# A change to a kernel

A Trainium2 kernel in raw Bass. Each change is traced through the code before it is run; then its result is given, and at the end why.

## The inputs

From the reference program:

~~~python
kernel_name = 'mk_macaron_d1_jaxref_r8_4e8ae1'
~~~

The reference program's inputs, by name, type and shape:

~~~text
L0_attn_x: float32 [4, 512, 128]
L0_attn_in_proj_w: float32 [512, 128]
L0_attn_conv_w: float32 [256, 1, 4]
L0_attn_conv_b: float32 [256]
L0_attn_x_proj_w: float32 [40, 256]
L0_attn_dt_proj_w: float32 [256, 8]
L0_attn_dt_proj_b: float32 [256]
L0_attn_A_log: float32 [256, 16]
L0_attn_D: float32 [256]
L0_attn_out_proj_w: float32 [128, 256]
L0_ffn_gate_w: float32 [8, 128]
L0_ffn_w1: float32 [8, 512, 128]
L0_ffn_w2: float32 [8, 128, 512]
L0_ffn_w3: float32 [8, 512, 128]
~~~

## The kernel

This version passes the check below. Parts that the changes do not touch are left out, as marked.

~~~python
from contextlib import ExitStack
import concourse.bass as bass
from concourse import mybir
B, L, H = 4, 512, 128
TILES = L // 128
F, E = 512, 8
FC = F // 128
DI, DS, DC, DR = 256, 16, 4, 8
DH = DI // 128
LN_EPS = 1e-5
JITTER = 2 * 0.01
BC_ROWS = 96
RING_A = 4
STATE_POSITIONS = 2.0
POOL_CHUNKS = (0, 1, 2, 3)
RING_Q = 4
RING_H = 5
def schedule():
    between = {}
    def put(at, *steps):
        between.setdefault(int(at), []).extend(steps)
    def gates(kind, b, at):
        put(at, ("stats", kind, b))
        put(at + 1, ("norm", kind, b))
        put(at + 3, ("turn", kind, b))
        put(at + 4, ("gate", kind, b))
        put(at + 6, ("weigh", kind, b))
        put(at + 8, ("gate_turn", kind, b))
    put(0, ("gate", "in", 0))
    put(2, ("weigh", "in", 0))
    put(4, ("gate_turn", "in", 0))
    for b in range(1, B):
        gates("in", b, 12 * b)
    def mixer(b, at, free):
        put(at, ("post", 1, b), ("stats", "mid", b))
        put(at + 1, ("norm", "mid", b))
        put(at + 3, ("turn", "mid", b))
        at = max(at + 4, free - 1)
        put(at, ("in_proj", b, 0))
        put(at + 1, ("in_proj", b, 1), ("conv", b))
        put(at + 2, ("in_proj", b, 2))
        put(at + 3, ("conv_silu", b), ("in_proj", b, 3))
        put(at + 4, ("x_dbl", b))
        put(at + 5, ("dt_proj", b, 0))
        put(at + 6, ("dt_proj", b, 1))
        put(at + 7, ("sp_one", b))
        put(at + 8, ("softplus", b))
        at += 9
        put(at, ("decays", b, 0))
        put(at, ("drive", b, 0))
        at += 1
        for s in range(DS):
            x = at + s * STATE_POSITIONS
            if s % 2 == 0 and s + 2 < DS:
                put(x + 1, ("decays", b, s // 2 + 1))
            put(x, ("scan", b, s, 0))
            put(x + STATE_POSITIONS / 3, ("scan", b, s, 1))
            if s + 1 < DS:
                put(x + 2 * STATE_POSITIONS / 3, ("drive", b, s + 1))
            put(x + 2 * STATE_POSITIONS / 3, ("read", b, s))
        at = int(at + DS * STATE_POSITIONS) + 1
        put(at, ("out_proj", b))
        gates("out", b, at)
        return at, at + 9
    steps, jobs = [("stats", "in", 0), ("norm", "in", 0), ("split", 0), ("turn", "in", 0)], []
    left = {1: [(1, b, e) for b in range(B) for e in range(E)],
            2: [(2, b, e) for b in range(B) for e in range(E)]}
    at, free, ready = 0, 0, {}
    owed = []
    def pay(n):
        for _ in range(min(n, len(owed))):
            steps.append(owed.pop(0))
    while left[1] or left[2]:
        k = len(jobs)
        can = left[2] and ready.get(left[2][0][1], 10 ** 9) <= at
# ... lines 76 to 79 left out
        else:
            pay(FC + 1)
            for p in sorted(p for p in between if p <= at):
                steps += between.pop(p)
            at += 1
            continue
        jobs.append(job)
        for f in range(FC):
            if job[:2] == (1, 0) and f == 0 and job[2] + 1 < E:
                steps.append(("split", job[2] + 1))
            steps.append(("up", k, f))
            pay(2 if f == 2 else 1)
            for p in sorted(p for p in between if p <= at):
                steps += between.pop(p)
            at += 1
        owed += [("down", k, 0), ("down", k, 1), ("spread", k), ("down", k, 2), ("down", k, 3)]
        if job[2] == E - 1:
            if job[0] == 1:
                free, ready[job[1]] = mixer(job[1], at + FC, free)
            else:
                put(at + FC, ("post", 2, job[1]))
    pay(FC + 1)
    for p in sorted(between):
        steps += between[p]
    return steps, jobs
def macaron_kernel(nc: bass.Bass, x, w13, w2, gate, in_proj, vecs, a_log, x_proj, dt_proj, out_proj,
                   ident, pick, rank, out):
    fp32, fp32r, bf16 = mybir.dt.float32, mybir.dt.float32r, mybir.dt.bfloat16
    ALU, ACT, AX = mybir.AluOpType, mybir.ActivationFunctionType, mybir.AxisListType
    STEPS, JOBS = schedule()
    SCRATCH_STAGES = ("turn", "gate", "gate_turn", "spread", "post", "in_proj", "x_dbl", "dt_proj",
                      "out_proj")
    USE, NORM, GATE, HALVED = {}, {}, {}, {}
    for step in STEPS:
        if step[0] in SCRATCH_STAGES:
# ... lines 115 to 121 left out
    LAST_JOB = {(ffn, b): k for k, (ffn, b, e) in enumerate(JOBS)}
    ADDS = [sum(1 for j in JOBS[:k + 1] if j[2]) for k in range(len(JOBS))]
    POSTS = [s for s in STEPS if s[0] == "post"]
    ctx = ExitStack()
    with ctx:
        def sb(name, shape, dt=fp32):
            return ctx.enter_context(nc.sbuf_tensor(name, shape, dt))
        def bank(name, shape=(128, 512), dt=fp32):
            return ctx.enter_context(nc.psum_tensor(name, list(shape), dt))
        def sem(name):
            return ctx.enter_context(nc.semaphore(name))
# ... lines 133 to 139 left out
        vec = sb("vec", [128, DH, DC + 3])
# ... lines 141 to 147 left out
        pick_bf = sb("pick_bf", [128, 40], bf16)
# ... lines 149 to 151 left out
        stats = sb("stats", [128, TILES, 6])
# ... lines 153 to 160 left out
        spread = sb("spread", [128, 2, L])
        scaled = sb("scaled", [128, 2, L])
        ysum = sb("ysum", [128, 2, L])
        GT = TILES
# ... lines 165 to 175 left out
        xs = sb("xs", [128, DH, DC - 1 + L])
# ... lines 177 to 181 left out
        drive = sb("drive", [128, DH, L])
        state = sb("state", [128, DH, L])
        prod = sb("prod", [128, 2, DH, L])
        decay = sb("decay", [128, RING_A, DH * L])
        bc = sb("bc", [BC_ROWS, L], bf16)
        staged = decay
        dt_relu, sp_exp, sp_one, sp_ln = drive, state, prod[:, 0], prod[:, 1]
        tanh_u = state
        bc_rest = prod[0:BC_ROWS, 0, 0, :]
        dt_low = prod[0:DR, 0, 1, :]
        bc_mid = prod[:, 1, 0, :].bitcast(bf16)[0:BC_ROWS, 0:L]
        ps_a = [bank(f"ps_a{i}") for i in range(2)]
        ps_b = [bank(f"ps_b{i}") for i in range(2)]
        ps_down = bank("ps_down")
        ps_B = bank("ps_B")
        ps_C = bank("ps_C")
        scratch = bank("scratch")
# ... lines 199 to 214 left out
        scratch_read = sem("scratch_read")
# ... lines 216 to 228 left out
        conv_done = sem("conv_done")
        tanh_u_done = sem("tanh_u_done")
        u_done = sem("u_done")
        tanh_z = sem("tanh_z")
        dt_low_done = sem("dt_low_done")
        bc_hi_done = sem("bc_hi_done")
        bc_done = sem("bc_done")
        sp_exp_done = sem("sp_exp_done")
# ... lines 237 to 239 left out
        mamba_set = sem("mamba_set")
        decay_done = sem("decay_done")
        B_done = sem("B_done")
        drive_done = sem("drive_done")
        scan_done = sem("scan_done")
        C_done = sem("C_done")
        prod_done = sem("prod_done")
        y_added = sem("y_added")
        gated = sem("gated")
        dve_chain = sem("dve_chain")
        pool_chain = sem("pool_chain")
        EARLY, LATE = 4, 6
        block = ctx.enter_context(nc.Block())
        def rows(name, b):
            return res[:, b * TILES:(b + 1) * TILES, :]
        def tile(ap, j):
            return ap[:, j * 128:(j + 1) * 128]
        def pool_chunks(n):
            return sum(1 for g in range(n % FC) if g in POOL_CHUNKS) + n // FC * len(POOL_CHUNKS)
        def h_is_done(engine, g):
            if g % FC in POOL_CHUNKS:
                engine.wait_ge(h_pool_done, pool_chunks(g + 1))
            else:
                engine.wait_ge(h_dve_done, g + 1 - pool_chunks(g + 1))
# ... lines 264 to 267 left out
            def load_w13(e):
                if e >= RING_A:
                    sp.wait_ge(w_lo_done, e - RING_A + 1)
                sp.dma_start(staged[:, e % RING_A, :], w13[:, e, :]).then_inc(w13_in[e % RING_A], 16)
# ... lines 272 to 294 left out
            def stats_(kind, b):
                n = NORM["norm", kind, b]
                pool.wait_ge(norm_stats, n + 1)
                nc.gpsimd.tensor_scalar(rstd[:, n % 2, :], mv[:, n % 2, :, 1], LN_EPS, None, ALU.add).then_inc(pool_chain, 1)
                chain[0] += 1
                pool.wait_ge(pool_chain, chain[0])
                nc.gpsimd.tensor_tensor(rstd[:, n % 2, :], rstd[:, n % 2, :], mhalf[:, :], ALU.pow).then_inc(norm_rstd, 1)
            def up(k, f):
                if f not in POOL_CHUNKS:
                    return
                g = k * FC + f
                pool.wait_ge(b_copied, pool_chunks(g + 1))
                pool.wait_ge(q_done, g + 1)
                nc.gpsimd.tensor_tensor(h[:, g % RING_H, :], h[:, g % RING_H, :], act[:, g % RING_Q, :],
                                        ALU.mult).then_inc(h_pool_done, 1)
            def down(k, f):
                ffn, b, e = JOBS[k]
                if f < FC - 1 or e == 0:
                    return
                n = ADDS[k]
                pool.wait_ge(scaled_done, k + 1)
                if n > 1:
                    pool.wait_ge(added, n - 1)
                nc.gpsimd.tensor_tensor(ysum[:, ffn - 1, :], ysum[:, ffn - 1, :], scaled[:, n % 2, :],
                                        ALU.add).then_inc(added, 1)
            def read(b, s):
                n = b * DS + s
                pool.wait_ge(prod_done, n + 1)
                if n:
                    pool.wait_ge(y_added, n)
                nc.gpsimd.tensor_tensor(y[:, :, :], y[:, :, :], prod[:, n % 2], ALU.add).then_inc(y_added, 1)
# ... lines 326 to 330 left out
        def _(sc):
# ... lines 332 to 338 left out
            def split(e):
                sc.wait_ge(w13_in[e % RING_A], 16 * (e // RING_A + 1))
                nc.scalar.activation(w13_hi[:, e, :], staged[:, e % RING_A, :], ACT.Copy).then_inc(w_hi_done, 1)
                if e == 1:
                    sc.wait_ge(late_in, 16 * LATE)
                    nc.scalar.activation(a_neg[:, :, :], a_neg[:, :, :], ACT.Exp).then_inc(a_exp, 1)
            def turn(kind, b):
                n = USE["turn", kind, b]
                sc.wait_ge(scratch_ready, n + 1)
                if kind == "mid":
                    nc.scalar.activation(xm[:, :], scratch[:, :], ACT.Copy).then_inc(scratch_read, 1)
                else:
                    nc.scalar.activation(x_hi[:, b, :], scratch[:, :], ACT.Copy).then_inc(x_hi_done, 1)
            def gate(kind, b):
                n = GATE["gate", kind, b]
                t = TILES
                sc.wait_ge(gate_gap, n + 1)
                nc.scalar.activation(expo[:, :, 0:t, :], gap[:, :, 0:t, :], ACT.Exp, scale=-1.0).then_inc(gate_exp, 1)
            def gate_turn(kind, b):
                sc.wait_ge(scratch_ready, USE["gate_turn", kind, b] + 1)
                nc.scalar.activation(wt[:, b, :], scratch_bf[0:3 * E, 0:L], ACT.Copy).then_inc(scratch_read, 1)
            def up(k, f):
                g = k * FC + f
                sc.wait_ge(up_done, g + 1)
                if g >= RING_Q:
                    h_is_done(sc, g - RING_Q)
                nc.scalar.activation(act[:, g % RING_Q, :], ps_a[g % 2][:, :], ACT.Tanh, scale=0.5).then_inc(act_done, 1)
                if f in POOL_CHUNKS:
                    if g >= RING_H:
                        sc.wait_ge(down_done, g - RING_H + 1)
                    nc.scalar.activation(h[:, g % RING_H, :], ps_b[g % 2][:, :], ACT.Copy).then_inc(b_copied, 1)
            def spread_(k):
                sc.wait_ge(scratch_ready, USE["spread", k] + 1)
                if k >= 2:
                    sc.wait_ge(scaled_done, k - 1)
                nc.scalar.activation(spread[:, k % 2, :], scratch[:, :], ACT.Copy).then_inc(scratch_read, 1)
            def in_proj_(b, i):
                sc.wait_ge(scratch_ready, USE["in_proj", b, i] + 1)
                if i < DH:
                    if b:
                        sc.wait_ge(conv_done, DH * b)
                    nc.scalar.activation(xs[:, i, DC - 1:], scratch[:, :], ACT.Copy).then_inc(scratch_read, 1)
                else:
                    if b:
                        sc.wait_ge(gated, b)
                    nc.scalar.activation(silu_z[:, i - DH, :], scratch[:, :], ACT.Tanh, scale=0.5).then_inc(tanh_z, 1)
            def conv_(b):
                if b:
                    sc.wait_ge(prod_done, DS * b)
                for i in range(DH):
                    sc.wait_ge(conv_done, DH * b + i + 1)
                    nc.scalar.activation(tanh_u[:, i, :], u[:, i, :], ACT.Tanh, scale=0.5).then_inc(tanh_u_done, 1)
            def x_dbl(b):
                sc.wait_ge(scratch_ready, USE["x_dbl", b] + 1)
                if b:
                    sc.wait_ge(y_added, DS * b)
                nc.scalar.activation(dt_low[:, :], scratch[BC_ROWS:BC_ROWS + DR, :], ACT.Copy, scale=0.5).then_inc(dt_low_done, 1)
                if b:
                    sc.wait_ge(B_done, DS * b)
                    sc.wait_ge(C_done, DS * b)
                nc.scalar.activation(bc[:, :], scratch[0:BC_ROWS, :], ACT.Copy, scale=0.5).then_inc(bc_hi_done, 1)
            def dt_proj_(b, i):
                sc.wait_ge(scratch_ready, USE["dt_proj", b, i] + 1)
                bias = vec[:, i, DC + 1:DC + 2]
                nc.scalar.activation(dt_relu[:, i, :], scratch[:, :], ACT.Relu, bias=bias)
                if i:
                    sc.wait_ge(u_done, DH * (b + 1))
                nc.scalar.activation(sp_exp[:, i, :], scratch[:, :], ACT.Abs, bias=bias).then_inc(scratch_read, 1)
                if i == DH - 1:
                    sc.wait_ge(scratch_read, USE["dt_proj", b, i] + 1)
                    nc.scalar.activation(sp_exp[:, :, :], sp_exp[:, :, :], ACT.Exp, scale=-1.0).then_inc(sp_exp_done, 1)
            def sp_one_(b):
                sc.wait_ge(sp_one_done, b + 1)
                nc.scalar.activation(sp_ln, sp_one, ACT.Ln).then_inc(sp_ln_done, 1)
            def decays(b, w):
                sc.wait_ge(dt_done, b + 1)
                if b == 0 and w == 0:
                    sc.wait_ge(w_lo_done, E)
                    sc.wait_ge(a_neg_done, 1)
                for s in (2 * w, 2 * w + 1):
                    n = b * DS + s
                    if n >= RING_A:
                        sc.wait_ge(scan_done, DH * (n - RING_A + 1))
                    for i in range(DH):
                        nc.scalar.activation(decay[:, n % RING_A, i * L:(i + 1) * L], dt[:, i, :], ACT.Exp,
                                             scale=a_neg[:, i, s:s + 1]).then_inc(decay_done, 1)
            stages = {"split": split, "turn": turn, "gate": gate, "gate_turn": gate_turn, "up": up,
                      "spread": spread_, "in_proj": in_proj_, "conv": conv_, "x_dbl": x_dbl,
                      "dt_proj": dt_proj_, "sp_one": sp_one_, "decays": decays}
            for stage, *which in STEPS:
# ... lines 429 to 431 left out
        def _(pe):
            pe.wait_ge(consts_cast, 1)
            def begin(*step):
                n = USE[step]
                if n:
                    pe.wait_ge(scratch_read, n)
                return n
            def turn(kind, b):
                begin("turn", kind, b)
                pe.wait_ge(norm_done, NORM["norm", kind, b] + 1)
                rows_ = xm[:, :].rearrange("p (t h) -> p t h", h=H) if kind == "mid" else normed
                for j in range(TILES):
                    last = nc.tensor.transpose(tile(scratch, j), rows_[:, j, :], eye[:, :])
                last.then_inc(scratch_ready, 1)
            def gate_(kind, b):
                begin("gate", kind, b)
                for j in range(TILES):
                    for n, (xx, gg) in enumerate(((x_hi, gate_hi), (x_hi, gate_lo), (x_lo, gate_hi))):
                        last = nc.tensor.matmul(scratch[:, j * E:(j + 1) * E], tile(xx[:, b, :], j), gg[:, :],
                                                start=(n == 0), stop=(n == 2))
                last.then_inc(scratch_ready, 1)
            def gate_turn(kind, b):
                begin("gate_turn", kind, b)
                pe.wait_ge(gate_done, GATE["gate", kind, b] + 1)
                for j in range(TILES):
                    last = nc.tensor.transpose(tile(scratch_bf[0:3 * E, :], j),
                                               wparts[:, j, :, :].rearrange("p c e -> p (c e)"), eye_bf[:, :])
                last.then_inc(scratch_ready, 1)
# ... lines 460 to 478 left out
            def spread_(k):
                ffn, b, e = JOBS[k]
                begin("spread", k)
                nc.tensor.matmul(scratch[:, :], pick_bf[0:3 * E, 32 + e:33 + e].broadcast_to([3 * E, 128]),
                                 wt[:, b, :], start=True, stop=True).then_inc(scratch_ready, 1)
            def down(k, f):
                ffn, b, e = JOBS[k]
                g = k * FC + f
                if f == 0:
                    if (ffn, b) == (1, 0):
                        pe.wait_ge(w2_in[e], 16)
                    if k:
                        pe.wait_ge(scaled_done, k)
                h_is_done(pe, g)
                nc.tensor.matmul(ps_down[:, :], w2_sb[:, e, f, :], h[:, g % RING_H, :],
                                 start=(f == 0), stop=(f == FC - 1)).then_inc(down_done, 1)
            def post(ffn, b):
                begin("post", ffn, b)
                pe.wait_ge(added, ADDS[LAST_JOB[ffn, b]])
                for j in range(TILES):
                    last = nc.tensor.transpose(tile(scratch, j), tile(ysum[:, ffn - 1, :], j), eye[:, :])
                last.then_inc(scratch_ready, 1)
            def in_proj_(b, i):
                begin("in_proj", b, i)
                if b == 0 and i == 0:
                    pe.wait_ge(late_in, 16 * LATE)
                nc.tensor.matmul(scratch[:, :], tile(in_w, i), xm[:, :], start=True, stop=True).then_inc(scratch_ready, 1)
            def x_dbl(b):
                begin("x_dbl", b)
                pe.wait_ge(u_done, DH * (b + 1))
                for i in range(DH):
                    last = nc.tensor.matmul(scratch[0:BC_ROWS + DR, :], x_w[:, i, :], u[:, i, :],
                                            start=(i == 0), stop=(i == DH - 1))
                last.then_inc(scratch_ready, 1)
            def dt_proj_(b, i):
                begin("dt_proj", b, i)
                pe.wait_ge(dt_low_done, b + 1)
                nc.tensor.matmul(scratch[:, :], tile(dt_w, i), dt_low[:, :], start=True, stop=True)\
                    .then_inc(scratch_ready, 1)
            def drive_(b, s):
                n = b * DS + s
                pe.wait_ge(bc_done, b + 1)
                if n:
                    pe.wait_ge(drive_done, n)
                nc.tensor.matmul(ps_B[:, :], pick_bf[0:BC_ROWS, s:s + 1].broadcast_to([BC_ROWS, 128]), bc[:, :],
                                 start=True, stop=True).then_inc(B_done, 1)
            def read(b, s):
                n = b * DS + s
                if n:
                    pe.wait_ge(prod_done, n)
                nc.tensor.matmul(ps_C[:, :], pick_bf[0:BC_ROWS, DS + s:DS + s + 1].broadcast_to([BC_ROWS, 128]),
                                 bc[:, :], start=True, stop=True).then_inc(C_done, 1)
            def out_proj_(b):
                begin("out_proj", b)
                pe.wait_ge(gated, b + 1)
                for j in range(TILES):
                    for i in range(DH):
                        last = nc.tensor.matmul(tile(scratch, j), tile(y[:, i, :], j), out_w[:, i, :],
                                                start=(i == 0), stop=(i == DH - 1))
                last.then_inc(scratch_ready, 1)
            stages = {"turn": turn, "gate": gate_, "gate_turn": gate_turn, "up": up, "spread": spread_,
                      "down": down, "post": post, "in_proj": in_proj_, "x_dbl": x_dbl, "dt_proj": dt_proj_,
                      "drive": drive_, "read": read, "out_proj": out_proj_}
            for stage, *which in STEPS:
                if stage in stages:
                    stages[stage](*which)
        @block.vector
        def _(dve):
            chain = [0]
            def then(instruction):
                chain[0] += 1
                instruction.then_inc(dve_chain, 1)
                dve.wait_ge(dve_chain, chain[0])
            TT, TS, STT = nc.vector.tensor_tensor, nc.vector.tensor_scalar, nc.vector.scalar_tensor_tensor
# ... lines 553 to 558 left out
            def split(e):
                dve.wait_ge(w_hi_done, e + 1)
                TT(w13_lo[:, e, :], staged[:, e % RING_A, :], w13_hi[:, e, :].bitcast(fp32),
                   ALU.subtract).then_inc(w_lo_done, 1)
                if e == 1:
                    dve.wait_ge(a_exp, 1)
                    TS(a_neg[:, :, :], a_neg[:, :, :], -1.0, None, ALU.mult).then_inc(a_neg_done, 1)
# ... lines 566 to 578 left out
            def norm(kind, b):
# ... lines 580 to 586 left out
                else:
# ... lines 588 to 590 left out
                    if at:
                        dve.wait_ge(scratch_ready, USE[("turn",) + tuple(others[at - 1])] + 1)
                for j in range(TILES):
                    last = TS(dst[:, j, :], xx[:, j, :], mv[:, n % 2, j, 0:1], rstd[:, n % 2, j:j + 1], ALU.subtract, ALU.mult)
                last.then_inc(norm_done, 1)
            def turn(kind, b):
                if kind == "mid":
                    return
                dve.wait_ge(x_hi_done, HALVED["turn", kind, b] + 1)
                TT(x_lo[:, b, :], scratch[:, :], x_hi[:, b, :].bitcast(fp32), ALU.subtract).then_inc(scratch_read, 1)
            def gate_(kind, b):
                n = GATE["gate", kind, b]
                use = USE["gate", kind, b]
                t = TILES
                def each(ap):
                    return ap.unsqueeze(2).broadcast_to([128, t, E])
                sco, siz, tmp, fst = score[:, 0:t, :], keep[:, 1, 0:t, :], gtmp[:, 0:t, :], first[:, 0:t]
                rnk = rank_sb[:, :].unsqueeze(1).broadcast_to([128, t, E])
                dve.wait_ge(scratch_ready, use + 1)
                nc.vector.tensor_copy(sco.rearrange("p t e -> p (t e)"), scratch[:, 0:t * E]).then_inc(scratch_read, 1)
                dve.wait_ge(scratch_read, use + 1)
                STT(siz, sco, -1.0, sco, ALU.mult, ALU.max)
                for i in range(2):
                    m, ht = top[:, i, 0:t], hot[:, i, 0:t, :]
                    src = sco if i == 0 else tmp
                    then(nc.vector.tensor_reduce(m, src, AX.X, ALU.max))
                    TT(gap[:, i, 0:t, :], each(m), sco, ALU.subtract)
                    then(TT(ht, src, each(m), ALU.is_equal))
                    then(TT(ht, ht, rnk, ALU.mult))
                    then(nc.vector.tensor_reduce(fst, ht, AX.X, ALU.max))
                    then(TT(ht, ht, each(fst), ALU.is_equal))
                    if i == 0:
                        then(STT(tmp, ht, -3.0e38, sco, ALU.mult, ALU.add))
                TT(keep[:, 0, 0:t, :], siz, each(top[:, 0, 0:t]), ALU.max)
                last = TT(keep[:, 1, 0:t, :], siz, each(top[:, 1, 0:t]), ALU.max)
                then(last)
                for i in range(2):
                    last = STT(keep[:, i, 0:t, :], keep[:, i, 0:t, :], JITTER, gap[:, i, 0:t, :], ALU.mult, ALU.is_ge)
                then(last)
                for i in range(2):
                    last = TS(gap[:, i, 0:t, :], gap[:, i, 0:t, :], 0.0, None, ALU.max)
                last.then_inc(gate_gap, 1)
                then(TT(keep[:, 1, 0:t, :], keep[:, 1, 0:t, :], hot[:, 0, 0:t, :], ALU.subtract))
# ... lines 634 to 636 left out
                def each(ap):
                    return ap.unsqueeze(2).broadcast_to([128, t, E])
# ... lines 639 to 660 left out
            def up(k, f):
                g = k * FC + f
                dve.wait_ge(act_done, g + 1)
                STT(act[:, g % RING_Q, :], act[:, g % RING_Q, :], 1.0, ps_a[g % 2][:, :], ALU.add, ALU.mult).then_inc(q_done, 1)
                if f in POOL_CHUNKS:
                    return
                if g >= RING_H:
                    dve.wait_ge(down_done, g - RING_H + 1)
                dve.wait_ge(q_done, g + 1)
                TT(h[:, g % RING_H, :], act[:, g % RING_Q, :], ps_b[g % 2][:, :], ALU.mult).then_inc(h_dve_done, 1)
            def down(k, f):
# ... lines 672 to 676 left out
                if e == 0:
                    dst = ysum[:, ffn - 1, :]
                    if b:
                        dve.wait_ge(scratch_ready, USE["post", ffn, b - 1] + 1)
                else:
                    n = ADDS[k]
                    dst = scaled[:, n % 2, :]
                    if n > 2:
                        dve.wait_ge(added, n - 2)
                TT(dst, ps_down[:, :], spread[:, k % 2, :], ALU.mult).then_inc(scaled_done, 1)
            def post(ffn, b):
                dve.wait_ge(scratch_ready, USE["post", ffn, b] + 1)
                xx = rows(res, b).rearrange("p t h -> p (t h)")
                STT(xx, scratch[:, :], 0.25, xx, ALU.mult, ALU.add).then_inc(scratch_read, 1)
            def conv_(b):
                if b:
                    dve.wait_ge(mamba_set, b)
                dve.wait_ge(scratch_read, USE["in_proj", b, DH - 1] + 1)
                for c in range(DC):
                    for i in range(DH):
                        src, tap = xs[:, i, c:c + L], vec[:, i, c:c + 1]
                        if c == 0:
                            last = TS(u[:, i, :], src, tap, vec[:, i, DC:DC + 1], ALU.mult, ALU.add)
                        else:
                            last = STT(u[:, i, :], src, tap, u[:, i, :], ALU.mult, ALU.add)
                        if c == DC - 1:
                            last.then_inc(conv_done, 1)
                    if c < DC - 1:
                        then(last)
            def conv_silu(b):
                for i in range(DH):
                    dve.wait_ge(tanh_u_done, DH * b + i + 1)
                    STT(u[:, i, :], tanh_u[:, i, :], 1.0, u[:, i, :], ALU.add, ALU.mult).then_inc(u_done, 1)
            def in_proj_(b, i):
                if i >= DH:
                    dve.wait_ge(tanh_z, DH * b + i - DH + 1)
                    STT(silu_z[:, i - DH, :], silu_z[:, i - DH, :], 1.0, scratch[:, :], ALU.add,
                        ALU.mult).then_inc(scratch_read, 1)
            def x_dbl(b):
                dve.wait_ge(bc_hi_done, b + 1)
                use = USE["x_dbl", b]
                if b:
                    dve.wait_ge(y_added, DS * b)
                STT(bc_rest[:, :], scratch[0:BC_ROWS, :], 0.5, bc[:, :], ALU.mult, ALU.subtract).then_inc(scratch_read, 1)
                dve.wait_ge(scratch_read, use + 1)
                then(nc.vector.tensor_copy(bc_mid[:, :], bc_rest[:, :]))
                nc.vector.tensor_copy(bc[32:64, :], bc_mid[32:64, :])
                TT(bc[64:96, :], bc_rest[64:96, :], bc_mid[64:96, :], ALU.subtract).then_inc(bc_done, 1)
            def sp_one_(b):
                dve.wait_ge(sp_exp_done, b + 1)
                TS(sp_one, sp_exp[:, :, :], 1.0, None, ALU.add).then_inc(sp_one_done, 1)
            def softplus(b):
                dve.wait_ge(sp_one_done, b + 1)
                STT(sp_exp[:, :, :], sp_one, -1.0, sp_exp[:, :, :], ALU.add, ALU.subtract)
                dve.wait_ge(sp_ln_done, b + 1)
                then(STT(sp_ln, sp_one, 1.0, sp_ln, ALU.is_gt, ALU.mult))
                then(TT(sp_exp[:, :, :], sp_ln, sp_exp[:, :, :], ALU.subtract))
                if b:
                    dve.wait_ge(decay_done, DH * DS * b)
                TT(dt[:, :, :], dt_relu[:, :, :], sp_exp[:, :, :], ALU.add).then_inc(dt_done, 1)
                for i in range(DH):
                    TS(y[:, i, :], u[:, i, :], vec[:, i, DC + 2:DC + 3], 0.5, ALU.mult, ALU.mult)
                dve.wait_ge(dt_done, b + 1)
                STT(dtu[:, :, :], dt[:, :, :], 0.5, u[:, :, :], ALU.mult, ALU.mult).then_inc(mamba_set, 1)
            def drive_(b, s):
                n = b * DS + s
                dve.wait_ge(B_done, n + 1)
                if s == 0:
                    dve.wait_ge(mamba_set, b + 1)
                else:
                    dve.wait_ge(scan_done, DH * n)
                TT(drive[:, :, :], dtu[:, :, :], ps_B[:, :].unsqueeze(1).broadcast_to([128, DH, L]),
                   ALU.mult).then_inc(drive_done, 1)
            def scan(b, s, i):
                n = b * DS + s
                dve.wait_ge(decay_done, DH * n + i + 1)
                dve.wait_ge(drive_done, n + 1)
                if n:
                    dve.wait_ge(prod_done, n)
                nc.vector.tensor_tensor_scan(state[:, i, :], decay[:, n % RING_A, i * L:(i + 1) * L], drive[:, i, :],
                                             0.0, ALU.mult, ALU.add).then_inc(scan_done, 1)
            def read(b, s):
                n = b * DS + s
                dve.wait_ge(C_done, n + 1)
                dve.wait_ge(scan_done, DH * (n + 1))
                if n >= 2:
                    dve.wait_ge(y_added, n - 1)
                TT(prod[:, n % 2], state[:, :, :], ps_C[:, :].unsqueeze(1).broadcast_to([128, DH, L]),
                   ALU.mult).then_inc(prod_done, 1)
            def out_proj_(b):
                dve.wait_ge(y_added, DS * (b + 1))
                STT(y[:, :, :], y[:, :, :], 0.5, silu_z[:, :, :], ALU.mult, ALU.mult).then_inc(gated, 1)
                dve.wait_ge(scratch_ready, USE["out_proj", b] + 1)
                xx = rows(res, b).rearrange("p t h -> p (t h)")
                TT(xx, scratch[:, :], xx, ALU.add).then_inc(scratch_read, 1)
            stages = {"split": split, "stats": stats_, "norm": norm, "turn": turn, "gate": gate_,
                      "weigh": weigh, "up": up, "down": down,
                      "post": post, "in_proj": in_proj_, "conv": conv_, "conv_silu": conv_silu, "x_dbl": x_dbl,
                      "sp_one": sp_one_, "softplus": softplus, "drive": drive_, "scan": scan, "read": read, "out_proj": out_proj_}
            for stage, *which in STEPS:
                if stage in stages:
                    stages[stage](*which)
def kernel(L0_attn_x, L0_attn_in_proj_w, L0_attn_conv_w, L0_attn_conv_b, L0_attn_x_proj_w, L0_attn_dt_proj_w,
# ... lines 780 to 784 left out
    def halves(a):
        a = np.asarray(a)
        return a.reshape(DH, 128, -1).transpose(1, 0, 2)
# ... lines 788 to 794 left out
    arrays = {
# ... lines 796 to 808 left out
        "rank": np.tile(np.arange(E, 0, -1, dtype=np.float32), (128, 1)),
# ... lines 810 to 812 left out
    args = [nc.dram_tensor(name, a.shape, mybir.dt.from_np(a.dtype), kind="ExternalInput").ap()
            for name, a in arrays.items()]
    out = nc.dram_tensor("out", (B * L, H), mybir.dt.float32, kind="ExternalOutput").ap()
# ... lines 816 to 819 left out
~~~

## The check

Each version is built for the chip and then run in the instruction-level simulator with its race detector on. The run must end, and the outputs must be finite and agree with the reference within bounds. A version can fail by a data race, a semaphore race, a deadlock, NaN or inf, wrong values, a read of memory that it has not written, or a refusal by the build. The simulator fills memory that was never written with NaN and refuses most reads of bytes that still belong to an earlier tile.

## Change 1, to the kernel above

~~~diff
--- before.py
+++ after.py
@@ -12,6 +12,9 @@
 BC_ROWS = 96
 RING_A = 4
 STATE_POSITIONS = 2.0
+NORM_LAG, POST_LAG, READY_LAG = 2, 1, 4
+SCRATCH_STAGES = ("turn", "gate", "gate_turn", "spread", "post", "in_proj", "x_dbl", "dt_proj", "out_proj")
+READ_LATER = ("turn", "gate", "post", "in_proj", "x_dbl", "out_proj")
 POOL_CHUNKS = (0, 1, 2, 3)
 RING_Q = 4
 RING_H = 5
@@ -21,55 +24,71 @@
         between.setdefault(int(at), []).extend(steps)
     def gates(kind, b, at):
         put(at, ("stats", kind, b))
-        put(at + 1, ("norm", kind, b))
-        put(at + 3, ("turn", kind, b))
-        put(at + 4, ("gate", kind, b))
-        put(at + 6, ("weigh", kind, b))
-        put(at + 8, ("gate_turn", kind, b))
+        put(at + NORM_LAG, ("norm", kind, b))
+        put(at + NORM_LAG + 1, ("turn", kind, b))
+        put(at + NORM_LAG + 3, ("gate", kind, b))
+        put(at + NORM_LAG + 6, ("weigh", kind, b))
+        put(at + NORM_LAG + 8, ("gate_turn", kind, b))
     put(0, ("gate", "in", 0))
     put(2, ("weigh", "in", 0))
     put(4, ("gate_turn", "in", 0))
     for b in range(1, B):
         gates("in", b, 12 * b)
     def mixer(b, at, free):
-        put(at, ("post", 1, b), ("stats", "mid", b))
-        put(at + 1, ("norm", "mid", b))
-        put(at + 3, ("turn", "mid", b))
-        at = max(at + 4, free - 1)
+        at += POST_LAG
+        put(at, ("post", 1, b))
+        put(at + 1, ("stats", "mid", b))
+        put(at + 1 + NORM_LAG, ("norm", "mid", b))
+        put(at + 2 + NORM_LAG, ("turn", "mid", b))
+        at += 3 + NORM_LAG
         put(at, ("in_proj", b, 0))
-        put(at + 1, ("in_proj", b, 1), ("conv", b))
-        put(at + 2, ("in_proj", b, 2))
-        put(at + 3, ("conv_silu", b), ("in_proj", b, 3))
-        put(at + 4, ("x_dbl", b))
-        put(at + 5, ("dt_proj", b, 0))
-        put(at + 6, ("dt_proj", b, 1))
-        put(at + 7, ("sp_one", b))
-        put(at + 8, ("softplus", b))
-        at += 9
-        put(at, ("decays", b, 0))
-        put(at, ("drive", b, 0))
-        at += 1
+        put(at + 1, ("in_proj", b, 1))
+        put(at + 2, ("conv", b, 0))
+        put(at + 3, ("conv", b, 1))
+        put(at + 5, ("conv_silu", b))
+        put(at + 6, ("x_dbl", b))
+        at = max(at + 8, free + 1)
+        put(at, ("dt_proj", b, 0))
+        put(at + 1, ("dt_proj", b, 1))
+        put(at + 2, ("sp_one", b))
+        put(at + 3, ("sp_rest", b))
+        put(at + 4, ("sp_sum", b), ("decays", b, 0), ("B", b, 0), ("mamba_set", b))
+        put(at + 5, ("drive", b, 0), ("B", b, 1))
+        put(at + 8, ("in_proj", b, 2))
+        put(at + 9, ("in_proj", b, 3))
+        at += 6
         for s in range(DS):
             x = at + s * STATE_POSITIONS
             if s % 2 == 0 and s + 2 < DS:
                 put(x + 1, ("decays", b, s // 2 + 1))
-            put(x, ("scan", b, s, 0))
+            put(x, ("C", b, s), ("scan", b, s, 0))
             put(x + STATE_POSITIONS / 3, ("scan", b, s, 1))
             if s + 1 < DS:
                 put(x + 2 * STATE_POSITIONS / 3, ("drive", b, s + 1))
+            if s + 2 < DS:
+                put(x + 2 * STATE_POSITIONS / 3, ("B", b, s + 2))
             put(x + 2 * STATE_POSITIONS / 3, ("read", b, s))
-        at = int(at + DS * STATE_POSITIONS) + 1
-        put(at, ("out_proj", b))
-        gates("out", b, at)
-        return at, at + 9
-    steps, jobs = [("stats", "in", 0), ("norm", "in", 0), ("split", 0), ("turn", "in", 0)], []
+        at = int(at + DS * STATE_POSITIONS)
+        put(at + 1, ("gate_y", b))
+        put(at + 2, ("out_proj", b))
+        gates("out", b, at + 3)
+        return at, at + 3 + NORM_LAG + READY_LAG
+    steps, jobs, late = [], [], []
     left = {1: [(1, b, e) for b in range(B) for e in range(E)],
             2: [(2, b, e) for b in range(B) for e in range(E)]}
     at, free, ready = 0, 0, {}
     owed = []
+    def emit(*new):
+        for step in new:
+            if late and step[0] in SCRATCH_STAGES:
+                steps.append(late.pop())
+            steps.append(step)
+            if step[0] in READ_LATER and step[:2] != ("turn", "mid"):
+                late.append(("read_" + step[0],) + step[1:])
     def pay(n):
         for _ in range(min(n, len(owed))):
-            steps.append(owed.pop(0))
+            emit(owed.pop(0))
+    emit(("stats", "in", 0), ("norm", "in", 0), ("split", 0), ("turn", "in", 0))
     while left[1] or left[2]:
         k = len(jobs)
         can = left[2] and ready.get(left[2][0][1], 10 ** 9) <= at
@@ -80,35 +99,39 @@
         else:
             pay(FC + 1)
             for p in sorted(p for p in between if p <= at):
-                steps += between.pop(p)
+                emit(*between.pop(p))
             at += 1
             continue
         jobs.append(job)
         for f in range(FC):
             if job[:2] == (1, 0) and f == 0 and job[2] + 1 < E:
-                steps.append(("split", job[2] + 1))
-            steps.append(("up", k, f))
+                emit(("split", job[2] + 1))
+            if (job[0], job[1], f) == (1, 0, 0) or job[2] == 0 and f == 0:
+                while late:
+                    steps.append(late.pop())
+            emit(("up", k, f))
+            while late:
+                steps.append(late.pop())
             pay(2 if f == 2 else 1)
             for p in sorted(p for p in between if p <= at):
-                steps += between.pop(p)
+                emit(*between.pop(p))
             at += 1
         owed += [("down", k, 0), ("down", k, 1), ("spread", k), ("down", k, 2), ("down", k, 3)]
         if job[2] == E - 1:
             if job[0] == 1:
                 free, ready[job[1]] = mixer(job[1], at + FC, free)
             else:
-                put(at + FC, ("post", 2, job[1]))
+                put(at + FC + POST_LAG, ("post", 2, job[1]))
     pay(FC + 1)
     for p in sorted(between):
-        steps += between[p]
+        emit(*between[p])
+    steps += late
     return steps, jobs
 def macaron_kernel(nc: bass.Bass, x, w13, w2, gate, in_proj, vecs, a_log, x_proj, dt_proj, out_proj,
                    ident, pick, rank, out):
     fp32, fp32r, bf16 = mybir.dt.float32, mybir.dt.float32r, mybir.dt.bfloat16
     ALU, ACT, AX = mybir.AluOpType, mybir.ActivationFunctionType, mybir.AxisListType
     STEPS, JOBS = schedule()
-    SCRATCH_STAGES = ("turn", "gate", "gate_turn", "spread", "post", "in_proj", "x_dbl", "dt_proj",
-                      "out_proj")
     USE, NORM, GATE, HALVED = {}, {}, {}, {}
     for step in STEPS:
         if step[0] in SCRATCH_STAGES:
@@ -183,13 +206,12 @@
         state = sb("state", [128, DH, L])
         prod = sb("prod", [128, 2, DH, L])
         decay = sb("decay", [128, RING_A, DH * L])
-        bc = sb("bc", [BC_ROWS, L], bf16)
+        bc = sb("bc", [BC_ROWS, 2, L], bf16)
         staged = decay
         dt_relu, sp_exp, sp_one, sp_ln = drive, state, prod[:, 0], prod[:, 1]
-        tanh_u = state
-        bc_rest = prod[0:BC_ROWS, 0, 0, :]
-        dt_low = prod[0:DR, 0, 1, :]
-        bc_mid = prod[:, 1, 0, :].bitcast(bf16)[0:BC_ROWS, 0:L]
+        tanh_u = xs[:, :, DC - 1:]
+        bc_rest = xs[0:BC_ROWS, 0, DC - 1:]
+        dt_low = xs[0:DR, 1, DC - 1:]
         ps_a = [bank(f"ps_a{i}") for i in range(2)]
         ps_b = [bank(f"ps_b{i}") for i in range(2)]
         ps_down = bank("ps_down")
@@ -376,33 +398,30 @@
                 sc.wait_ge(scratch_ready, USE["in_proj", b, i] + 1)
                 if i < DH:
                     if b:
-                        sc.wait_ge(conv_done, DH * b)
+                        sc.wait_ge(bc_done, b)
+                        sc.wait_ge(scratch_read, USE["dt_proj", b - 1, DH - 1] + 1)
                     nc.scalar.activation(xs[:, i, DC - 1:], scratch[:, :], ACT.Copy).then_inc(scratch_read, 1)
                 else:
                     if b:
                         sc.wait_ge(gated, b)
                     nc.scalar.activation(silu_z[:, i - DH, :], scratch[:, :], ACT.Tanh, scale=0.5).then_inc(tanh_z, 1)
-            def conv_(b):
-                if b:
-                    sc.wait_ge(prod_done, DS * b)
-                for i in range(DH):
-                    sc.wait_ge(conv_done, DH * b + i + 1)
-                    nc.scalar.activation(tanh_u[:, i, :], u[:, i, :], ACT.Tanh, scale=0.5).then_inc(tanh_u_done, 1)
+            def conv_(b, i):
+                sc.wait_ge(conv_done, DH * b + i + 1)
+                nc.scalar.activation(tanh_u[:, i, :], u[:, i, :], ACT.Tanh, scale=0.5).then_inc(tanh_u_done, 1)
             def x_dbl(b):
                 sc.wait_ge(scratch_ready, USE["x_dbl", b] + 1)
-                if b:
-                    sc.wait_ge(y_added, DS * b)
                 nc.scalar.activation(dt_low[:, :], scratch[BC_ROWS:BC_ROWS + DR, :], ACT.Copy, scale=0.5).then_inc(dt_low_done, 1)
-                if b:
-                    sc.wait_ge(B_done, DS * b)
-                    sc.wait_ge(C_done, DS * b)
-                nc.scalar.activation(bc[:, :], scratch[0:BC_ROWS, :], ACT.Copy, scale=0.5).then_inc(bc_hi_done, 1)
+                if b >= 2:
+                    sc.wait_ge(B_done, DS * (b - 1))
+                    sc.wait_ge(C_done, DS * (b - 1))
+                nc.scalar.activation(bc[:, b % 2, :], scratch[0:BC_ROWS, :], ACT.Copy, scale=0.5).then_inc(bc_hi_done, 1)
             def dt_proj_(b, i):
                 sc.wait_ge(scratch_ready, USE["dt_proj", b, i] + 1)
                 bias = vec[:, i, DC + 1:DC + 2]
+                if b:
+                    sc.wait_ge(scan_done, DH * DS * b)
+                    sc.wait_ge(prod_done, DS * b)
                 nc.scalar.activation(dt_relu[:, i, :], scratch[:, :], ACT.Relu, bias=bias)
-                if i:
-                    sc.wait_ge(u_done, DH * (b + 1))
                 nc.scalar.activation(sp_exp[:, i, :], scratch[:, :], ACT.Abs, bias=bias).then_inc(scratch_read, 1)
                 if i == DH - 1:
                     sc.wait_ge(scratch_read, USE["dt_proj", b, i] + 1)
@@ -422,7 +441,7 @@
                     for i in range(DH):
                         nc.scalar.activation(decay[:, n % RING_A, i * L:(i + 1) * L], dt[:, i, :], ACT.Exp,
                                              scale=a_neg[:, i, s:s + 1]).then_inc(decay_done, 1)
-            stages = {"split": split, "turn": turn, "gate": gate, "gate_turn": gate_turn, "up": up,
+            stages = {"split": split, "turn": turn, "read_gate": gate, "gate_turn": gate_turn, "up": up,
                       "spread": spread_, "in_proj": in_proj_, "conv": conv_, "x_dbl": x_dbl,
                       "dt_proj": dt_proj_, "sp_one": sp_one_, "decays": decays}
             for stage, *which in STEPS:
@@ -515,19 +534,19 @@
                 pe.wait_ge(dt_low_done, b + 1)
                 nc.tensor.matmul(scratch[:, :], tile(dt_w, i), dt_low[:, :], start=True, stop=True)\
                     .then_inc(scratch_ready, 1)
-            def drive_(b, s):
+            def spread_B(b, s):
                 n = b * DS + s
                 pe.wait_ge(bc_done, b + 1)
                 if n:
                     pe.wait_ge(drive_done, n)
-                nc.tensor.matmul(ps_B[:, :], pick_bf[0:BC_ROWS, s:s + 1].broadcast_to([BC_ROWS, 128]), bc[:, :],
+                nc.tensor.matmul(ps_B[:, :], pick_bf[0:BC_ROWS, s:s + 1].broadcast_to([BC_ROWS, 128]), bc[:, b % 2, :],
                                  start=True, stop=True).then_inc(B_done, 1)
-            def read(b, s):
+            def spread_C(b, s):
                 n = b * DS + s
                 if n:
                     pe.wait_ge(prod_done, n)
                 nc.tensor.matmul(ps_C[:, :], pick_bf[0:BC_ROWS, DS + s:DS + s + 1].broadcast_to([BC_ROWS, 128]),
-                                 bc[:, :], start=True, stop=True).then_inc(C_done, 1)
+                                 bc[:, b % 2, :], start=True, stop=True).then_inc(C_done, 1)
             def out_proj_(b):
                 begin("out_proj", b)
                 pe.wait_ge(gated, b + 1)
@@ -538,7 +557,7 @@
                 last.then_inc(scratch_ready, 1)
             stages = {"turn": turn, "gate": gate_, "gate_turn": gate_turn, "up": up, "spread": spread_,
                       "down": down, "post": post, "in_proj": in_proj_, "x_dbl": x_dbl, "dt_proj": dt_proj_,
-                      "drive": drive_, "read": read, "out_proj": out_proj_}
+                      "B": spread_B, "C": spread_C, "out_proj": out_proj_}
             for stage, *which in STEPS:
                 if stage in stages:
                     stages[stage](*which)
@@ -593,12 +612,10 @@
                 for j in range(TILES):
                     last = TS(dst[:, j, :], xx[:, j, :], mv[:, n % 2, j, 0:1], rstd[:, n % 2, j:j + 1], ALU.subtract, ALU.mult)
                 last.then_inc(norm_done, 1)
-            def turn(kind, b):
-                if kind == "mid":
-                    return
+            def read_turn(kind, b):
                 dve.wait_ge(x_hi_done, HALVED["turn", kind, b] + 1)
                 TT(x_lo[:, b, :], scratch[:, :], x_hi[:, b, :].bitcast(fp32), ALU.subtract).then_inc(scratch_read, 1)
-            def gate_(kind, b):
+            def read_gate(kind, b):
                 n = GATE["gate", kind, b]
                 use = USE["gate", kind, b]
                 t = TILES
@@ -684,56 +701,59 @@
                     if n > 2:
                         dve.wait_ge(added, n - 2)
                 TT(dst, ps_down[:, :], spread[:, k % 2, :], ALU.mult).then_inc(scaled_done, 1)
-            def post(ffn, b):
+            def read_post(ffn, b):
                 dve.wait_ge(scratch_ready, USE["post", ffn, b] + 1)
                 xx = rows(res, b).rearrange("p t h -> p (t h)")
                 STT(xx, scratch[:, :], 0.25, xx, ALU.mult, ALU.add).then_inc(scratch_read, 1)
-            def conv_(b):
-                if b:
+            def conv_(b, i):
+                if b and i == 0:
                     dve.wait_ge(mamba_set, b)
-                dve.wait_ge(scratch_read, USE["in_proj", b, DH - 1] + 1)
+                dve.wait_ge(scratch_read, USE["in_proj", b, i] + 1)
                 for c in range(DC):
-                    for i in range(DH):
-                        src, tap = xs[:, i, c:c + L], vec[:, i, c:c + 1]
-                        if c == 0:
-                            last = TS(u[:, i, :], src, tap, vec[:, i, DC:DC + 1], ALU.mult, ALU.add)
-                        else:
-                            last = STT(u[:, i, :], src, tap, u[:, i, :], ALU.mult, ALU.add)
-                        if c == DC - 1:
-                            last.then_inc(conv_done, 1)
-                    if c < DC - 1:
+                    src, tap = xs[:, i, c:c + L], vec[:, i, c:c + 1]
+                    if c == 0:
+                        last = TS(u[:, i, :], src, tap, vec[:, i, DC:DC + 1], ALU.mult, ALU.add)
+                    else:
+                        last = STT(u[:, i, :], src, tap, u[:, i, :], ALU.mult, ALU.add)
+                    if c == DC - 1:
+                        last.then_inc(conv_done, 1)
+                    else:
                         then(last)
             def conv_silu(b):
                 for i in range(DH):
                     dve.wait_ge(tanh_u_done, DH * b + i + 1)
                     STT(u[:, i, :], tanh_u[:, i, :], 1.0, u[:, i, :], ALU.add, ALU.mult).then_inc(u_done, 1)
-            def in_proj_(b, i):
+            def read_in_proj(b, i):
                 if i >= DH:
                     dve.wait_ge(tanh_z, DH * b + i - DH + 1)
                     STT(silu_z[:, i - DH, :], silu_z[:, i - DH, :], 1.0, scratch[:, :], ALU.add,
                         ALU.mult).then_inc(scratch_read, 1)
-            def x_dbl(b):
+            def read_x_dbl(b):
                 dve.wait_ge(bc_hi_done, b + 1)
-                use = USE["x_dbl", b]
+                STT(bc_rest[:, :], scratch[0:BC_ROWS, :], 0.5, bc[:, b % 2, :], ALU.mult, ALU.subtract)\
+                    .then_inc(scratch_read, 1)
+                dve.wait_ge(scratch_read, USE["x_dbl", b] + 1)
+                nc.vector.tensor_copy(bc[32:64, b % 2, :], bc_rest[32:64, :])
+                then(nc.vector.tensor_copy(bc[64:96, b % 2, :], bc_rest[64:96, :]))
+                TT(bc[64:96, b % 2, :], bc_rest[64:96, :], bc[64:96, b % 2, :], ALU.subtract).then_inc(bc_done, 1)
+            def sp_one_(b):
+                dve.wait_ge(sp_exp_done, b + 1)
                 if b:
                     dve.wait_ge(y_added, DS * b)
-                STT(bc_rest[:, :], scratch[0:BC_ROWS, :], 0.5, bc[:, :], ALU.mult, ALU.subtract).then_inc(scratch_read, 1)
-                dve.wait_ge(scratch_read, use + 1)
-                then(nc.vector.tensor_copy(bc_mid[:, :], bc_rest[:, :]))
-                nc.vector.tensor_copy(bc[32:64, :], bc_mid[32:64, :])
-                TT(bc[64:96, :], bc_rest[64:96, :], bc_mid[64:96, :], ALU.subtract).then_inc(bc_done, 1)
-            def sp_one_(b):
-                dve.wait_ge(sp_exp_done, b + 1)
                 TS(sp_one, sp_exp[:, :, :], 1.0, None, ALU.add).then_inc(sp_one_done, 1)
-            def softplus(b):
+            def sp_rest(b):
                 dve.wait_ge(sp_one_done, b + 1)
                 STT(sp_exp[:, :, :], sp_one, -1.0, sp_exp[:, :, :], ALU.add, ALU.subtract)
+            def sp_sum(b):
                 dve.wait_ge(sp_ln_done, b + 1)
                 then(STT(sp_ln, sp_one, 1.0, sp_ln, ALU.is_gt, ALU.mult))
                 then(TT(sp_exp[:, :, :], sp_ln, sp_exp[:, :, :], ALU.subtract))
                 if b:
                     dve.wait_ge(decay_done, DH * DS * b)
                 TT(dt[:, :, :], dt_relu[:, :, :], sp_exp[:, :, :], ALU.add).then_inc(dt_done, 1)
+            def mamba_set_(b):
+                if b:
+                    dve.wait_ge(gated, b)
                 for i in range(DH):
                     TS(y[:, i, :], u[:, i, :], vec[:, i, DC + 2:DC + 3], 0.5, ALU.mult, ALU.mult)
                 dve.wait_ge(dt_done, b + 1)
@@ -763,16 +783,18 @@
                     dve.wait_ge(y_added, n - 1)
                 TT(prod[:, n % 2], state[:, :, :], ps_C[:, :].unsqueeze(1).broadcast_to([128, DH, L]),
                    ALU.mult).then_inc(prod_done, 1)
-            def out_proj_(b):
+            def gate_y(b):
                 dve.wait_ge(y_added, DS * (b + 1))
                 STT(y[:, :, :], y[:, :, :], 0.5, silu_z[:, :, :], ALU.mult, ALU.mult).then_inc(gated, 1)
+            def read_out_proj(b):
                 dve.wait_ge(scratch_ready, USE["out_proj", b] + 1)
                 xx = rows(res, b).rearrange("p t h -> p (t h)")
                 TT(xx, scratch[:, :], xx, ALU.add).then_inc(scratch_read, 1)
-            stages = {"split": split, "stats": stats_, "norm": norm, "turn": turn, "gate": gate_,
-                      "weigh": weigh, "up": up, "down": down,
-                      "post": post, "in_proj": in_proj_, "conv": conv_, "conv_silu": conv_silu, "x_dbl": x_dbl,
-                      "sp_one": sp_one_, "softplus": softplus, "drive": drive_, "scan": scan, "read": read, "out_proj": out_proj_}
+            stages = {"split": split, "stats": stats_, "norm": norm, "read_turn": read_turn, "read_gate": read_gate,
+                      "weigh": weigh, "up": up, "down": down, "read_post": read_post, "read_in_proj": read_in_proj,
+                      "conv": conv_, "conv_silu": conv_silu, "read_x_dbl": read_x_dbl, "sp_one": sp_one_,
+                      "sp_rest": sp_rest, "sp_sum": sp_sum, "mamba_set": mamba_set_, "drive": drive_, "scan": scan,
+                      "read": read, "gate_y": gate_y, "read_out_proj": read_out_proj}
             for stage, *which in STEPS:
                 if stage in stages:
                     stages[stage](*which)
~~~

### Trace

1. Inventory, in diff order.
   - Lag constants, `SCRATCH_STAGES` and `READ_LATER` become global.
   - `gates` and `mixer` get new positions. `in_proj` 2 and 3 move behind `dt_proj`, and `B`, `C`, `sp_rest`, `sp_sum`, `mamba_set`, `gate_y` become own steps.
   - `emit`/`late` place a `read_*` step after its scratch step.
   - `bc` gets two halves; `tanh_u`, `bc_rest`, `dt_low` move into `xs`; `bc_mid` goes.
   - ACT: new waits in `in_proj_`, `conv_`, `x_dbl`, `dt_proj_`; `gate` runs at `read_gate`.
   - PE: `spread_B`, `spread_C` read `bc[:, b % 2, :]`.
   - DVE: `read_*` stages, per-half `conv_`, split softplus, `gate_y`, new stage table.

2. `late`. `emit` pops one entry before every scratch step and appends at most one after it, so the list holds at most one. Can a scratch use lack its increment? `turn` mid, `gate_turn`, `spread`, `dt_proj` and `in_proj` i<2 are incremented by ACT. `read_turn`, `read_gate`, `read_post`, `read_in_proj` i>=2, `read_x_dbl` and `read_out_proj` increment on DVE. Each use has exactly one, and PE's `begin` serialises them, so a wait on `scratch_read` has one meaning. `steps += late` covers the last `post`.

3. Could a consumer precede its delayed read? Start: `turn in 0` leaves `read_turn`, flushed before `up(0,0)` by the `(1, 0, 0)` test. Key 0 `gate`: flushed after the `up` at position 1, and `weigh` is at 2. Middle: `post(1,0)` sits at 36+1=37, flushed after the `up` of 38, and `stats mid` follows at 38. `out_proj(0)` is at 90, flushed there before `dt_proj(1,1)`, ahead of `stats out` at 91. The idle branch (`pay(FC + 1)`) has no `up` and hence no such flush; whether it is entered depends on job selection, lines left out. It stays open until step 9.

4. `xs` sharing. Conv reads `xs[:, i, c:c+L]` for c=0..3; only c=3 increments `conv_done`, after three `then` waits. ACT's `tanh_u` write to columns 3 onward waits `conv_done` 2b+i+1, and the three pad columns are untouched. `conv_silu` reads it and increments `u_done`; PE `x_dbl` waits `u_done` 2(b+1), and ACT writes `dt_low` only after that `scratch_ready`. `bc_rest` is written by DVE after `bc_hi_done`, in half 0, while `dt_low` is in half 1. Next batch: `in_proj_` waits `bc_done` b and `scratch_read` past `dt_proj(b-1,1)`, so both reads are over. The types stay fp32, and `dt_low` keeps partitions 0:8.

5. `bc`. ACT writes half b%2 with rows 0:96. For b=2 the old content is batch 0's: waits `B_done` 16 and `C_done` 16 close it; b=3 waits 32. DVE computes rest, waits `scratch_read`, copies rows 32:64 and 64:96 as bf16, waits through `then`, and subtracts rows 64:96 in place. Does losing `bc_mid` change the numbers? bf16(rest) is now stored first in the destination, the same middle value; the third part is again rest minus middle. All operands of each instruction start in one quadrant. `bc_done` follows the other writes on the FIFO DVE queue, and its `then` wait separates the in-place subtraction from the copies.

6. Softplus aliases. `dt_relu` is `drive` and `sp_exp` is `state`: ACT `dt_proj_` now waits `scan_done` 32b and `prod_done` 16b, which finishes every scan and every state read of the former batch. The removed `u_done` wait guarded `tanh_u` in `state`, no longer there. `sp_one` writes `prod[:,0]` after `y_added` 16b; `sp_ln` in `prod[:,1]` follows `sp_one_done`. `sp_rest` writes `sp_exp`; `sp_sum` places a completed `then` instruction before reading it. The final add increments `dt_done`, awaited by `mamba_set_`; `drive(b,0)` waits `mamba_set` b+1 before overwriting `dt_relu`.

7. `y`. `mamba_set_` writes it after `gated` b. Is PE's `out_proj(b-1)` read over? For b=1: free=88, `gate_y` 89, `out_proj` 90, `dt_proj(1,0)` 89, `dt_proj(1,1)` 90 but inserted later. Emitting the latter flushes `read_out_proj(0)`, which waits `scratch_ready`; `mamba_set(1)` is at 93. Closed by DVE order through that wait. `silu_z` is protected by `gated` b.

8. State loop. Keys truncate: x holds `C`, `scan` 0, `scan` 1; x+1 holds `decays` (even s), `drive` s+1, `B` s+2, `read` s. First: `B0`, `drive0`, `B1` at 54-55 for batch 0, `scan` at 56. `B(n)` waits `drive_done` n and `drive(n)` waits `B_done` n+1: `B2` comes after `drive1`. Middle s=6: `decays` w=4 waits `scan_done` 10 then 12, both from scans before it. Last s=15 has neither `drive` nor `B` behind it, and `C15` waits `prod_done` 15. `ps_B` and `ps_C` each change hands by semaphore, so no bank collision.

9. `xm` is the less comfortable place. `in_proj(b,2..3)` still read it late, while `norm mid` of b+1 overwrites it. Batch 0: reads at 58, 59; `norm mid 1` at 68+1+1+2=72. Batch 1: reads 97, 98; norm 104. Batch 2: reads at 136, 137; `norm mid 3` sits at T+8, with T the end of FFN1 of batch 3. If all FFN1 jobs precede FFN2, T=128 and the norm falls at 136, before `in_proj(2,3)`. If FFN2 jobs alternate from 100, T=156, norm 164, safe; `ready` is then 221 and jobs run until 224, without idling. The selection lines and the mid branch of `norm` are left out, so no fault can be fixed on them. The strict FFN2-first choice would open the idle case of step 3; that too is unseen.

10. Other orders. `conv(b,0)` waits `mamba_set` b: batch 1 conv at 76 against 54, batch 2 at 108 against 93. `in_proj(2,0)` at 106 follows `dt_proj(1,1)` at 90. `post` at T+5 precedes the next same-FFN `down` write at T+7. `gate_turn out 0` at 101 precedes the earliest FFN2 spread, six positions after a start no earlier than 97. `norm in 3` and `stats mid 0` share key 38 in index order. The stage tables name every emitted step that has work.

11. Weighing: the printed dependencies close, with one timing-dependent reuse of `xm` resting on unseen selection. The riskiest printed access is `dt_low`/`bc_rest` inside `xs`; it is closed by `sc.wait_ge(bc_done, b)` and `sc.wait_ge(scratch_read, USE["dt_proj", b - 1, DH - 1] + 1)`. The forecast is a pass, with deadlock or a race around `xm` as the main residue.

Verdict before the run: it passes the check (chance of passing: 66 in 100).

### Result

The version passed the check.

## Why change 1 passed

A near version deadlocked:

~~~text
DeadlockException: Deadlock detected!
simulate(): machine quiescent with 25 timeline(s) still parked — deadlock:
  core 0 I-1287: parked on SemWait { wait: SyncWait { sync_type: semaphore, id: 130, ant_name: Some("gate_gap"), wait_mode: sem_ge_imm, wait_value: Some(1), wait_reg: None }, receive_overhead_ns: 8 }
  core 0 I-3210: parked on SemWait { wait: SyncWait { sync_type: semaphore, id: 136, ant_name: Some("q_done"), wait_mode: sem_ge_imm, wait_value: Some(2), wait_reg: None }, receive_overhead_ns: 12 }
[cut]
~~~

From that version to this one:

~~~diff
--- before.py
+++ after.py
@@ -442,5 +442,5 @@
                         nc.scalar.activation(decay[:, n % RING_A, i * L:(i + 1) * L], dt[:, i, :], ACT.Exp,
                                              scale=a_neg[:, i, s:s + 1]).then_inc(decay_done, 1)
-            stages = {"split": split, "turn": turn, "gate": gate, "gate_turn": gate_turn, "up": up,
+            stages = {"split": split, "turn": turn, "read_gate": gate, "gate_turn": gate_turn, "up": up,
                       "spread": spread_, "in_proj": in_proj_, "conv": conv_, "x_dbl": x_dbl,
                       "dt_proj": dt_proj_, "sp_one": sp_one_, "decays": decays}
~~~

ACT executes its stages in `STEPS` order, and its `gate` stage blocks on `sc.wait_ge(gate_gap, n + 1)`. After the change `gate_gap` is raised by DVE in `read_gate`, a step that `emit` keeps in `late`. For the first gate the order is `up(0,0)`, `gate`, `up(0,1)`, `read_gate`, because `late` is drained after the next `up`.

The keeping line is `"read_gate": gate` in ACT's table: ACT then runs `up(0,1)` first, raises `act_done` to 2, DVE's `up` finishes, and DVE reaches `read_gate`.

The near version had `"gate": gate`. ACT stops at `gate_gap` 1, before `up(0,1)`. DVE needs `act_done` 2 before it can go on to `read_gate`. That is a cycle. The message fits: I-1287 waits for `gate_gap` 1. I-3210 waits for `q_done` 2, which DVE raises only in `up(0,1)`. It is not Pool's `up` with g=1, which first waits for `b_copied` 2, raised by ACT's `up(0,1)`; nor is it DVE, whose own `q_done` wait is never emitted, since `POOL_CHUNKS` holds all four chunks. It is probably PE's `up`, whose lines are left out. DVE's parked wait is cut from the message, so its place in the cycle is likely, read from the code.

The deciding rule comes from the code, with the Trainium skill's statement that ScalarE and VectorE queues are strict FIFO: a wait must not precede, on its own queue, work that its increment needs.

The trace in hindsight. The forecast was right. One inventory item is false: in step 1, ACT's `conv_` gains no new wait, it only loses its `prod_done` wait. The deciding move of the `gate` consumer appears only as an inventory line in step 1; steps 2 and 3 follow the delayed reads but never ask what ACT does between `gate` and `read_gate`, and step 11 names the `xs` aliases as riskiest instead. Step 3's own placement, "flushed after the `up` at position 1", was the fact needed. The counts recompute: `out_proj(0)` 90, `mamba_set(1)` 93, the waits 10 and 12, norm at 136 or 164. Step 9 and the idle case of step 3 rest on left-out selection lines. The pass settles both doubts for the simulated run and the schedule actually drawn; on a chip, not run.

To carry over. When one engine's half of a step is moved later in a shared step list, check that every other engine's wait on it moves behind the same intervening steps, here ACT's `gate_gap` wait behind the next `up`.
